# A change to a kernel

A Trainium2 kernel in Tile. Each change is traced through the code before it is run; then its result is given, and at the end why.

## The kernel

This version passes the check below.

~~~python
import collections
import types
from contextlib import ExitStack
import numpy as np
import concourse.bass as bass
import concourse.tile as tile
from concourse import mybir
from concourse._compat import with_exitstack
from concourse.masks import make_identity
F32 = mybir.dt.float32
F32R = mybir.dt.float32r
BF16 = mybir.dt.bfloat16
I32 = mybir.dt.int32
AF = mybir.ActivationFunctionType
ALU = mybir.AluOpType
AX = mybir.AxisListType
PSUM = bass.MemoryType.PSUM
P = 128
SEQ = 64
HEADS = 16
HD = 8
NT = 4
GT = NT * P
GB = GT // SEQ
NU = 2
SG = GB // NU
TU = SG * SEQ
NP = HEADS // 2
NPAIR = GB // 2
NC = NP // 2
HID = 512
NC4 = HID // P
SCALE = HD ** -0.5
BIG = 2.0 ** 100
NQ = 4
NK = HEADS // NQ
QUART = P // NK
R_PAD, R_MAX = 0, 49
R_STEP = 11
R_LAST = (3 * NK - 1) * R_STEP
R_RUN = 6
MQ = 16
MK = 32
LAG = 3
W_COLS = {
    0: dict(wq1=P, wk1=P, wv1=P, wo1=P, wq2=P, wk2=P, wv2=P, wo2=P, fc2=HID),
    1: dict(wq=P, wqr=P, wk=P, wkr=P, wv=P, wo=P),
}
W_COLS[2] = W_COLS[3] = W_COLS[0]
W_WIDTH = 4 * P + HID
W_PUT = {0: ("wq1", "wk1", "wq2", "wk2"), 1: ("wq", "wqr", "wk", "wkr")}
W_PUT[2] = W_PUT[3] = W_PUT[0]
W_KEPT = {n: [name for name in W_COLS[n] if name not in W_PUT[n]] for n in W_COLS}
COLS = ["L0_ln1_g", "L0_ln1_b", "L0_ln2_g", "L0_ln2_b", "L0_ln3_g", "L0_ln3_b", "L1_norm_w",
        "L2_g1", "L2_b1", "L2_g2", "L2_b2", "L3_bq1", "L3_bk1", "L3_bq2", "L3_bk2",
        "L3_bv1", "L3_bv2",
        *[f"L{n}_bf1_{c}" for n in (0, 2, 3) for c in range(NC4)]]
B_PUT = ("L3_bq1", "L3_bk1", "L3_bq2", "L3_bk2")
ROWS = ["L0_bo1", "L0_bo2", "L0_bf2", "L2_bo1", "L2_g1", "L2_b1", "L2_bo2", "L2_g2", "L2_b2", "L2_bf2",
        "L2_g3", "L2_b3", "L3_bo1", "L3_bo2", "L3_bf2"]
K_COS, K_SIN, K_CAUSAL, K_WIDTH = 0, 64, 128, 192
VO = 32
VW = 16
BUFS = dict(
    m=4, s=1, w=1, st=3, mv=3, rstd=3, xn=3, hT=3, ctx=3, t=2, mx=2, d=2, mt=2, ms=2, e=4, a=2, sums=2, inv=1, z=3, oT=2,
    mask_t=1, mask_q=1, mask_k=1, qk=4,
    qx=3, kx=2, v=2, mr=3,
)
LAID_OUT = ("qx", "kx", "v", "mr")
IN_TURN = [kind for kind in BUFS if kind != "m"]
class Buf:
    def __init__(self, kind=None):
        self.kind, self.writers, self.readers, self.users, self.t = kind, [], [], set(), None
class Part:
    def __init__(self, engine, us, run, block, form):
        self.engine, self.us, self.run, self.block, self.form = engine, us, run, block, form
        self.before, self.after = set(), []
class Plan:
    AFTER = dict(PE=0.3, DVE=0.15, ACT=0.15, POOL=0.15, SP=0.1)
    SWITCH, SAME, HURRY, HOLD_UP, DMA_LAG, KB_US, PERIOD, SAVED = 0.15, 3.0, 12.0, 0.4, 2.4, 350.0, 10.0, 3.0
    def __init__(self):
        self.parts, self.block, self.short = [], 0, []
    def add(self, engine, us, run, reads=(), writes=(), fresh=(), form=None, kb=0, hurry=False, lag=0.0):
        p = Part(engine, us, run, self.block, form)
        p.fresh, p.kb, p.hurry, p.lag = tuple(fresh), kb, hurry, lag
        for b in reads:
            p.before.update(b.writers)
        for b in writes:
            p.before.update(b.writers, b.readers)
        for b in reads:
            b.readers.append(p)
        for b in writes:
            if b.readers:
                b.writers, b.readers = [], []
            b.writers.append(p)
        for b in (*reads, *writes):
            if b.kind:
                b.users.add(p)
        p.before.discard(p)
        for q in p.before:
            q.after.append(p)
        self.parts.append(p)
        return p
    def end_of(self, block):
        return block * self.PERIOD - self.SAVED * sum(block > n for n in self.short)
    def length(self, p):
        return p.us + p.lag + (self.DMA_LAG + p.kb / self.KB_US if p.engine == "SP" else 0.0)
    def order(self):
        for p in reversed(self.parts):
            p.due = min([self.end_of(p.block), *(q.due - self.AFTER[p.engine] for q in p.after)]) - self.length(p)
        for n, p in enumerate(self.parts):
            p.key = p.due - (self.HURRY if p.hurry else 0.0), n
            p.waits, p.ready, p.held = len(p.before), 0.0, []
        free = {kind: [0.0] * n for kind, n in BUFS.items()}
        turn = {}
        for p in self.parts:
            p.need = collections.Counter(b.kind for b in p.fresh)
            p.turn = {}
            for kind in p.need:
                if kind in IN_TURN:
                    p.turn[kind] = turn.setdefault(kind, 0)
                    turn[kind] += 1
            for b in p.fresh:
                b.left, b.until = len(b.users), 0.0
                for q in b.users:
                    q.held.append(b)
        turn = dict.fromkeys(turn, 0)
        queues = {}
        for p in self.parts:
            if not p.waits:
                queues.setdefault(p.engine, []).append(p)
        engine_at, form_of, dma_at, now, out = {}, {}, 0.0, 0.0, []
        def begin_at(p):
            at = p.ready
            for kind, n in p.need.items():
                if p.turn.get(kind, turn.get(kind)) != turn.get(kind) or len(free[kind]) < n:
                    return None
                at = max(at, *free[kind][:n])
            return at
        while len(out) < len(self.parts):
            started, later = False, []
            for engine in list(queues):
                queue = queues[engine]
                if engine_at.get(engine, 0.0) > now + 1e-9:
                    later.append(engine_at[engine])
                    continue
                able, soon = [], []
                for p in queue:
                    at = begin_at(p)
                    if at is None:
                        continue
                    us = p.us + (self.SWITCH if p.form and p.form != form_of.get(engine) else 0.0)
                    key = p.key[0] - (self.SAME if p.form and p.form == form_of.get(engine) else 0.0), p.key[1]
                    if at <= now + 1e-9:
                        able.append((key, p, us))
                    else:
                        soon.append((at, key))
                        later.append(at)
                able.sort(key=lambda a: a[0])
                for key, p, us in able:
                    if any(k < key and at < now + us - self.HOLD_UP for at, k in soon):
                        continue
                    break
                else:
                    continue
                queue.remove(p)
                for kind in p.need:
                    if kind in turn:
                        turn[kind] += 1
                for b in p.fresh:
                    free[b.kind].pop(0)
                form_of[engine] = p.form or form_of.get(engine)
                p.at, p.us_ = now, us
                end = engine_at[engine] = now + us
                if engine == "SP":
                    dma_at = max(dma_at, end) + p.kb / self.KB_US
                    end = dma_at + self.DMA_LAG + p.lag
                for b in p.held:
                    b.left -= 1
                    b.until = max(b.until, end + self.AFTER[engine])
                    if not b.left:
                        free[b.kind].append(b.until)
                for q in p.after:
                    q.waits -= 1
                    q.ready = max(q.ready, end + (self.AFTER[engine] + (engine != "SP") * p.lag
                                                  if q.engine != engine or engine == "SP" else 0.0))
                    if not q.waits:
                        queues.setdefault(q.engine, []).append(q)
                out.append(p)
                started = True
            if not started:
                assert later, "the plan is stuck"
                now = min(later)
        self.span = now
        return out
@with_exitstack
def kernel_body(ctx, tc, x, ctxT, mask, w0, w1, w2, w3, f0, f2, f3, cols, rows, consts, factors, out):
    nc = tc.nc
    ng = x.shape[0] // GT
    cp = ctx.enter_context(tc.tile_pool(name="const", bufs=1))
    pools = {}
    for kind, n in BUFS.items():
        if kind in LAID_OUT:
            continue
        space = {"space": PSUM} if kind in ("m", "s", "w") else {}
        pools[kind] = ctx.enter_context(tc.tile_pool(name=f"p_{kind}", bufs=n, **space))
    def make(b, shape, dtype, name):
        b.t = pools[b.kind].tile(shape, dtype, tag=b.kind, name=name)
        return b.t
    x_dram = x.rearrange("(g t p) d -> g p t d", t=NT, p=P)
    out_dram = out.rearrange("(g t p) d -> g p t d", t=NT, p=P)
    xs = [cp.tile([P, NT, P], F32, tag=f"x{g}", name=f"x{g}") for g in range(ng)]
    col_sb = cp.tile([P, len(COLS)], F32, tag="cols", name="col_sb")
    col_put = cp.tile([P, len(B_PUT)], F32, tag="col_put", name="col_put")
    row_sb = cp.tile([P, len(ROWS) * P], F32, tag="rows", name="row_sb")
    const_sb = cp.tile([P, K_WIDTH], F32, tag="consts", name="const_sb")
    mask_i = cp.tile([P, SEQ], I32, tag="mask_i", name="mask_i")
    ws = [cp.tile([P, W_WIDTH], F32, tag=f"w{i}", name=f"w{i}") for i in range(2)]
    w_put = [cp.tile([P, 4, P], F32, tag=f"wp{i}", name=f"wp{i}") for i in range(2)]
    f_high, f_low = (cp.tile([P, HID], F32R, tag=f"f_{t}", name=f"f_{t}") for t in ("high", "low"))
    ident = cp.tile([P, P], F32, tag="ident", name="ident")
    ident_b = cp.tile([P, P], BF16, tag="ident_b", name="ident_b")
    nhalf = cp.tile([P, NT], F32, tag="nhalf", name="nhalf")
    wide = cp.tile([P, BUFS["kx"] + BUFS["qx"], NQ, GT], F32, tag="wide", name="wide")
    vbds = [cp.tile([P, NPAIR, HEADS, VO], F32, tag=f"v{i}", name=f"v{i}") for i in range(BUFS["v"])]
    minus = cp.tile([P, SEQ], BF16, tag="minus", name="minus")
    minus_row = cp.tile([P, 1], F32, tag="minus_row", name="minus_row")
    mrs = [cp.tile([P, NQ, TU], BF16, tag=f"mr{i}", name=f"mr{i}") for i in range(BUFS["mr"])]
    pad = cp.tile([P, SEQ], F32, tag="pad", name="pad")
    pick_q = cp.tile([SEQ, SEQ // MQ, P], BF16, tag="pick_q", name="pick_q")
    pick_k = cp.tile([SEQ, SEQ // MK, NK, MK], BF16, tag="pick_k", name="pick_k")
    self_sees = cp.tile([P, SEQ], F32, tag="self_sees", name="self_sees")
    plan = Plan()
    add = plan.add
    X = [Buf() for _ in range(ng)]
    W, WP = [Buf(), Buf()], [Buf(), Buf()]
    F, COL, COLP, CONST, MASKI, IDENT, IDENTB, PADS, MRS = (Buf() for _ in range(9))
    ROW = {name: Buf() for name in ROWS}
    MASKS = {"causal": Buf(), "self": Buf(), "cross": Buf()}
    PICKS = Buf()
    def wt(n, name):
        start = W_KEPT[n].index(name) * P
        return ws[n % 2][:, start:start + W_COLS[n][name]]
    def wp(n, name):
        return w_put[n % 2][:, W_PUT[n].index(name)]
    def load_weights(n, put):
        w = (w0, w1, w2, w3)[n]
        width, at = w.shape[1], 0
        for name, cols_in in W_COLS[n].items():
            if name.startswith("wo"):
                for h in range(2):
                    nc.sync.dma_start(
                        wt(n, name)[h * SEQ:(h + 1) * SEQ],
                        bass.AP(
                            tensor=w.tensor, offset=w.offset + at + h * P,
                            ap=[[VW * width, HEADS // 2], [width, HD], [1, P]],
                        ),
                    )
                at += 2 * P
            else:
                to = put.t[:, W_PUT[n].index(name)] if name in W_PUT[n] else wt(n, name)
                nc.sync.dma_start(to, w[:, at:at + cols_in])
                at += cols_in
    def put_weights(n, name, put):
        w = put.t[:, W_PUT[n].index(name)].rearrange("p (k h d) -> p k d h", k=NK, d=HD)
        to = wp(n, name).rearrange("p (k d h) -> p k d h", k=NK, d=HD)
        if name.startswith("wq"):
            nc.vector.tensor_scalar(to, w, SCALE, None, ALU.mult)
        else:
            nc.vector.tensor_copy(to, w)
    def plan_weights(n):
        put = Buf("xn")
        def load():
            make(put, [P, 4, P], F32, "put")
            load_weights(n, put)
        add("SP", 6.0, load, writes=[W[n % 2], put], fresh=[put], kb=700)
        for name in W_PUT[n]:
            add("DVE", 0.35, lambda name=name: put_weights(n, name, put), [put], [WP[n % 2]])
    def put_rows(to, of, width, per_head=True):
        step = of.ap[0][0]
        for k in range(NK):
            nc.sync.dma_start(to[k * QUART:(k + 1) * QUART], bass.AP(
                tensor=of.tensor, offset=of.offset + (k * QUART * step if per_head else 0),
                ap=[[step, HD], [HD * step if per_head else 0, NQ], [1, width]],
            ))
    def plan_mlp_weights(n):
        fc = Buf("xn")
        def load():
            nc.sync.dma_start(make(fc, [P, HID], F32, "fc"), {0: f0, 2: f2, 3: f3}[n])
        def terms():
            nc.vector.tensor_copy(f_high, fc.t)
            nc.vector.tensor_tensor(f_low, fc.t, f_high.bitcast(F32), ALU.subtract)
        add("SP", 0.45, load, writes=[fc], fresh=[fc], kb=256)
        add("DVE", 1.2, terms, [fc], [F])
    def col(name):
        i = COLS.index(name)
        return col_sb[:, i:i + 1]
    def row(name):
        i = ROWS.index(name)
        return row_sb[:, i * P:(i + 1) * P].unsqueeze(1).to_broadcast([P, NT, P])
    causal = const_sb[:, K_CAUSAL:K_CAUSAL + SEQ]
    by_seq = lambda m: m.unsqueeze(1).to_broadcast([P, GB, SEQ])
    rope_cos, rope_sin = (by_seq(const_sb[:, k:k + SEQ]) for k in (K_COS, K_SIN))
    masks = {
        name: (cp.tile([P, SEQ // MK, SEQ], BF16, tag=f"{name}_k", name=f"{name}_k"),
               cp.tile([P, SEQ // MQ, SEQ], BF16, tag=f"{name}_q", name=f"{name}_q"))
        for name in MASKS
    }
    def lay_out_picks():
        nc.vector.memset(pick_q, 0.0)
        row = pick_q.ap[0][0]
        for j in range(3):
            n = min(R_RUN, MQ - R_RUN * j)
            for b in range(SEQ // MQ):
                to = bass.AP(tensor=pick_q.tensor, offset=pick_q.offset + b * P + j * R_STEP + 1,
                             ap=[[row, SEQ], [3 * R_STEP, NK], [1, n]])
                at = MQ * b + R_RUN * j
                nc.vector.tensor_copy(to, ident[0:SEQ, at:at + n].unsqueeze(1).to_broadcast([SEQ, NK, n]))
        for b in range(SEQ // MK):
            nc.vector.tensor_copy(
                pick_k[:, b], ident[0:SEQ, MK * b:MK * (b + 1)].unsqueeze(1).to_broadcast([SEQ, NK, MK]))
    def plan_picks():
        pm = Buf("m")
        def turn():
            make(pm, [P, SEQ], F32, "pm")
            for b in range(SEQ // MQ):
                nc.tensor.matmul(pm.t, pick_q[:, b], ident_b[0:SEQ, 0:SEQ], start=b == 0, stop=b == SEQ // MQ - 1)
        def lay_out():
            for m in mrs:
                nc.vector.tensor_copy(
                    m.rearrange("p n (b q) -> p (n b) q", q=SEQ), pm.t.unsqueeze(1).to_broadcast([P, NQ * SG, SEQ]))
        add("DVE", 3.0, lay_out_picks, [IDENT], [PICKS])
        add("PE", 0.5, turn, [PICKS, IDENTB], [pm], [pm], "full")
        add("DVE", 2.6, lay_out, [pm], [MRS])
    def plan_mask(name, sees, reads):
        mt_, pm, pb, by_query, by_key = Buf("mask_t"), Buf("m"), Buf("m"), Buf("mask_q"), Buf("mask_k")
        def lay_out():
            m = make(mt_, [P, 2, SEQ], F32, "mask_t")
            nc.vector.tensor_scalar(m, sees.unsqueeze(1).to_broadcast([P, 2, SEQ]), 1.0, BIG, ALU.subtract, ALU.mult)
            nc.vector.tensor_copy(make(by_query, [P, SEQ], BF16, "mask_q"), m[:, 0, :])
        def turn():
            make(by_key, [P, SEQ], BF16, "mask_k")
            nc.tensor.transpose(make(pm, [P, P], F32, "pm"), mt_.t.rearrange("p e k -> p (e k)"), ident)
        def put():
            make(pb, [P, SEQ // MK + SEQ // MQ, SEQ], F32, "pb")
            for b in range(SEQ // MK):
                nc.tensor.matmul(pb.t[:, b], pick_k[:, b].rearrange("p k r -> p (k r)"), by_key.t[0:SEQ], start=True, stop=True)
            for b in range(SEQ // MQ):
                nc.tensor.matmul(pb.t[:, SEQ // MK + b], pick_q[:, b], by_query.t[0:SEQ], start=True, stop=True)
        def keep():
            nc.vector.tensor_copy(masks[name][0], pb.t[:, 0:SEQ // MK])
            nc.vector.tensor_scalar(masks[name][1], pb.t[:, SEQ // MK:], minus_row, None, ALU.subtract)
        add("DVE", 0.5, lay_out, reads, [mt_, by_query], [mt_, by_query])
        add("PE", 0.3, turn, [mt_, IDENT], [pm], [pm, by_key], "full")
        add("DVE", 0.3, lambda: nc.vector.tensor_copy(by_key.t, pm.t[:, 0:SEQ]), [pm], [by_key])
        add("PE", 0.6, put, [by_query, by_key, PICKS], [pb], [pb], "full")
        add("DVE", 0.8, keep, [pb, IDENT], [MASKS[name]])
    def lay_out_pads():
        nc.vector.tensor_copy(pad, mask_i)
        nc.vector.tensor_mul(self_sees, causal, pad)
    def plan_normalized(g, eps, rms=False):
        xg = xs[g]
        st, mv, rstd, xn = Buf("st"), Buf("mv"), Buf("rstd"), Buf("xn")
        def stats(ts):
            if ts[0] == 0:
                make(st, [P, NT, 6], F32, "st")
            for t in ts:
                nc.vector.bn_stats(st.t[:, t, :], xg[:, t, :])
        def gathered():
            make(mv, [P, NT, 2], F32, "mv")
            for t in range(NT):
                nc.vector.bn_aggr(mv.t[:, t, :], st.t[:, t, :])
        def spread():
            r = make(rstd, [P, NT], F32, "rstd")
            if rms:
                nc.gpsimd.tensor_tensor(r, mv.t[:, :, 0], mv.t[:, :, 0], ALU.mult)
                nc.gpsimd.tensor_tensor(r, r, mv.t[:, :, 1], ALU.add)
                nc.gpsimd.tensor_scalar(r, r, eps, None, ALU.add)
            else:
                nc.gpsimd.tensor_scalar(r, mv.t[:, :, 1], eps, None, ALU.add)
            nc.gpsimd.tensor_tensor(r, r, nhalf, ALU.pow)
        def scaled(ts):
            if ts[0] == 0:
                make(xn, [P, NT, P], F32, "xn")
            for t in ts:
                r = rstd.t[:, t:t + 1]
                if rms:
                    nc.vector.tensor_scalar(xn.t[:, t, :], xg[:, t, :], r, None, ALU.mult)
                else:
                    nc.vector.tensor_scalar(xn.t[:, t, :], xg[:, t, :], mv.t[:, t, 0:1], r, ALU.subtract, ALU.mult)
        for ts in ((0, 1), (2, 3)):
            add("DVE", 0.57, lambda ts=ts: stats(ts), [X[g]], [st], [st] if ts[0] == 0 else [])
        add("DVE", 0.65, gathered, [st], [mv], [mv])
        add("POOL", 1.7 if rms else 1.3, spread, [mv], [rstd], [rstd])
        add("DVE", 0.84, lambda: scaled((0, 1)), [X[g], mv, rstd], [xn], [xn])
        add("DVE", 0.84, lambda: scaled((2, 3)), [X[g], mv, rstd], [xn])
        return xn
    def plan_transposed(src, reads, dst, evacuate):
        pt = Buf("m")
        def turn():
            make(pt, [P, NT, P], F32, "pt")
            make(dst, [P, GT], F32, "turned")
            for t in range(NT):
                nc.tensor.transpose(pt.t[:, t, :], src()[:, t, :], ident)
        add("PE", 0.5, turn, [*reads, IDENT], [pt], [pt, dst], "full")
        add("ACT", 0.78, lambda: evacuate(dst.t, pt.t.rearrange("p t d -> p (t d)")), [pt], [dst])
    def plan_affine(g, xn, gain, bias):
        xg = xs[g]
        add("POOL", 1.28, lambda: nc.gpsimd.tensor_tensor(xg, xn.t, row(gain), ALU.mult), [xn, ROW[gain]], [X[g]])
        add("POOL", 1.28, lambda: nc.gpsimd.tensor_tensor(xg, xg, row(bias), ALU.add), [ROW[bias]], [X[g]])
    def plan_hidden(s, g, out_bias, kind="hT"):
        xg = xs[g]
        norm = s["norm"]
        if norm == "post_ln":
            xn = plan_normalized(g, s["post_eps"])
            plan_affine(g, xn, s["g"], s["b"])
        src, reads, xn = (lambda: xg), [X[g]], None
        if norm is not None:
            xn = plan_normalized(g, s["eps"], norm == "rms")
            src, reads = (lambda: xn.t), [xn]
        scale = col(s["g"]) if norm in ("ln", "rms", "post") and "g" in s else 1.0
        bias = col(s["b"]) if norm in ("ln", "post") and "b" in s else 0.0
        hT = Buf(kind)
        plan_transposed(src, [*reads, COL], hT,
                        lambda to, pt: nc.scalar.activation(to, pt, AF.Identity, scale=scale, bias=bias))
        if norm == "post":
            plan_affine(g, xn, s["g"], s["b"])
        if out_bias:
            add("POOL", 1.28, lambda: nc.gpsimd.tensor_tensor(xg, xg, row(out_bias), ALU.add), [ROW[out_bias]], [X[g]])
        return hT
    def in_sequences(a):
        return a.rearrange("p (b k) -> p b k", b=GB)
    def tokens_of(b):
        return slice(b * SEQ, (b + 1) * SEQ)
    def plan_operand(side, both, n, w, wr, src, bias=None, pad_by=None):
        a, b, r = Buf("m"), Buf("m"), Buf("t")
        to = lambda: both.t[:, side]
        def project(out, w, i, first=False):
            if first and i == 0:
                for pm in (a, b) if wr is not None else (a,):
                    make(pm, [P, GT], F32, "pm")
                if side == 0:
                    make(both, [P, 2, GT], F32, "qk")
                if wr is not None:
                    make(r, [P, GT], F32, "t")
            half = slice(i * TU, (i + 1) * TU)
            nc.tensor.matmul(out.t[:, half], w, src.t[:, half], start=True, stop=True)
        mine = Buf()
        done = lambda: both.users.add(plan.parts[-1])
        fresh = [a, *([both] if side == 0 else []), *([b, r] if wr is not None else [])]
        for i in range(2):
            add("PE", 0.48, lambda i=i: project(a, w, i, True), [src, WP[n % 2]], [a, r, both], [] if i else fresh, "full")
        if wr is not None:
            for i in range(2):
                add("PE", 0.48, lambda i=i: project(b, wr, i), [src, WP[n % 2]], [b, r], form="full")
            add("DVE", 0.7, lambda: nc.vector.tensor_tensor(
                in_sequences(to()), in_sequences(a.t), rope_cos, ALU.mult), [a, CONST], [mine])
            done()
            add("DVE", 0.7, lambda: nc.vector.tensor_tensor(
                in_sequences(r.t), in_sequences(b.t), rope_sin, ALU.mult), [b, CONST], [r])
            add("POOL", 1.28, lambda: nc.gpsimd.tensor_tensor(to(), to(), r.t, ALU.add), [r], [mine])
        elif pad_by is not None:
            add("DVE", 0.7, lambda: nc.vector.tensor_tensor(
                in_sequences(to()), in_sequences(a.t), by_seq(pad_by), ALU.mult), [a, PADS], [mine])
        elif bias is not None:
            add("ACT", 0.7, lambda: nc.scalar.activation(to(), a.t, AF.Identity, bias=bias), [a, COLP], [mine])
        else:
            add("ACT", 0.6, lambda: nc.scalar.copy(to(), a.t), [a], [mine])
        done()
        return mine
    counts = dict(kx=0, qx=0, v=0, mr=0)
    def next_of(kind):
        i = counts[kind] % BUFS[kind]
        counts[kind] += 1
        return i
    def plan_spread(both, k, q):
        kx, qx, placed = Buf("kx"), Buf("qx"), Buf()
        def place():
            i, j = next_of("kx"), BUFS["kx"] + next_of("qx")
            kx.t, qx.t = wide[:, i], wide[:, j]
            row = wide.ap[0][0]
            for h in range(NQ):
                to = bass.AP(
                    tensor=wide.tensor, offset=wide.offset + h * row + i * NQ * GT + h * GT,
                    ap=[[NQ * row, QUART], [(j - i) * NQ * GT, 2], [1, GT]],
                )
                nc.sync.dma_start(to, both.t[h::NQ])
        add("SP", 2.5, place, [k, q, both], [placed, kx, qx], [kx, qx], kb=512)
        return kx, qx
    def quarter(k, rows=QUART):
        return slice(k * QUART, k * QUART + rows)
    def score_steps(f, kp, to):
        both = [(i, c) for i in range(2) for c in range(2)]
        if f.mask:
            for b in range(SEQ // MK):
                keys = slice(b * MK, (b + 1) * MK)
                for i, c in both:
                    row = quarter(2 * kp + i)
                    yield (to[c * SEQ:(c + 1) * SEQ, i].rearrange("p t n k -> p (t n) k")[:, :, keys], masks[f.mask][0][row, b],
                           ident_b[row, row].unsqueeze(1).to_broadcast([QUART, 2 * NQ, MK]), b == 0, False)
                yield 1
        for t in range(2):
            for i, c in both:
                row, tokens = quarter(2 * kp + i), tokens_of(SG * f.u + 2 * t + c)
                yield (to[c * SEQ:(c + 1) * SEQ, i, t], f.both.t[row, 1, tokens], f.kx.t[row, :, tokens],
                       not f.mask, t == 1 or not f.mask)
            yield 4
    def weight_steps(f, kp, to):
        both = [(i, c) for i in range(2) for c in range(2)]
        for b in range(SEQ // MQ if f.mask else 1):
            queries = slice(b * MQ, (b + 1) * MQ) if f.mask else slice(None)
            for i, c in both:
                row = quarter(2 * kp + i)
                yield (to[c * SEQ:(c + 1) * SEQ, i].rearrange("p h n q -> p n h q")[:, :, :, queries],
                       masks[f.mask][1][row, b] if f.mask else minus[row],
                       f.mr.t[row].rearrange("p n (h c q) -> p c n h q", h=2, c=2)[:, c, :, :, queries], b == 0, False)
            yield 0.5 if f.mask else 2
        for h in range(2):
            for i, c in both:
                row, tokens = quarter(2 * kp + i), tokens_of(SG * f.u + 2 * h + c)
                yield (to[c * SEQ:(c + 1) * SEQ, i, h], f.both.t[row, 0, tokens], f.qx.t[row, :, tokens], False, h == 1)
            yield 4
    turns = Buf()
    def plan_pair(new, old):
        for step in range(2):
            sc, sw = Buf("s"), Buf("w")
            kn, ko = step, 1 - step
            def run(new=new, old=old, step=step, sc=sc, sw=sw, kn=kn, ko=ko):
                steps = []
                if new:
                    make(sc, [P, 2, 2, NQ, SEQ], F32, "sc")
                    if step == 0:
                        make(new.mx, [P, NU, NK, NQ], F32, "mx")
                    steps.append(score_steps(new, kn, sc.t))
                if old:
                    make(sw, [P, 2, 2, NQ, SEQ], F32, "sw")
                    if step == 0:
                        for e in old.es:
                            make(e, [P, 2, 2, NQ, SEQ], F32, "e")
                    steps.append(weight_steps(old, ko, sw.t))
                done = [0] * len(steps)
                while steps:
                    i = done.index(min(done))
                    for m in steps[i]:
                        if not isinstance(m, tuple):
                            done[i] += m
                            break
                        nc.tensor.matmul(m[0], m[1], m[2], start=m[3], stop=m[4])
                    else:
                        del steps[i], done[i]
            reads, writes, fresh, us = [], [turns], [], 0.1
            if new:
                reads += [new.both, new.kx, *new.given]
                writes += [sc]
                fresh += [sc, *([new.mx] if step == 0 else [])]
                us += 0.45
            if old:
                reads += [old.both, old.qx, old.mr, *old.given]
                writes += [sw]
                fresh += [sw, *(old.es if step == 0 else [])]
                us += 0.55
            plan.block = (old or new).block
            add("PE", us, run, reads, writes, fresh, "quarters", hurry=True)
            if new:
                plan.block = new.block
                add("DVE", 1.25, lambda sc=sc, kn=kn: nc.vector.tensor_reduce(
                    new.mx.t[:, :, 2 * kn:2 * kn + 2].rearrange("p t k h -> p k t h"), sc.t, AX.X, ALU.max
                ), [sc], [new.mx], hurry=True)
            if old:
                plan.block = old.block
                add("ACT", 1.02, lambda sw=sw, ko=ko: nc.scalar.activation(
                    old.es[ko].t.rearrange("p i h n q -> p (i h n q)"), sw.t.rearrange("p i h n q -> p (i h n q)"), AF.Exp
                ), [sw], [old.es[ko]], hurry=True)
        if new:
            plan.block = new.block
            plan_maxima(new)
        if old:
            plan.block = old.block
            plan_averages(old)
    def plan_maxima(f):
        d, mt, pmx, ms = Buf("d"), Buf("mt"), Buf("m"), Buf("ms")
        def split():
            make(mt, [P, NU, NK, 3, NQ], BF16, "mt")
            make(d, [P, NU, NK, NQ], F32, "d")
            to = [mt.t[:, :, :, i] for i in range(3)]
            nc.gpsimd.tensor_copy(to[0], f.mx.t)
            nc.gpsimd.tensor_tensor(d.t, f.mx.t, to[0], ALU.subtract)
            nc.gpsimd.tensor_copy(to[1], d.t)
            nc.gpsimd.tensor_tensor(to[2], d.t, to[1], ALU.subtract)
        def turn():
            make(pmx, [3 * HEADS, NU, P], BF16, "pmx")
            make(ms, [3 * HEADS, TU], BF16, "ms")
            for t in range(NU):
                nc.tensor.transpose(pmx.t[:, t, :], mt.t[:, t].rearrange("p k i h -> p (k i h)"), ident_b)
        def place():
            f.mr.t = mrs[next_of("mr")]
            nc.sync.dma_start(f.mr.t[0:R_LAST + 1:R_STEP], ms.t)
        add("POOL", 1.0, split, [f.mx], [mt, d], [mt, d])
        add("PE", 0.15, turn, [mt, IDENTB], [pmx], [pmx, ms], "maxima")
        add("ACT", 0.37, lambda: nc.scalar.copy(ms.t, pmx.t.rearrange("p t q -> p (t q)")), [pmx], [ms])
        add("SP", 0.87, place, [ms, MRS], [f.mr], [f.mr], kb=60)
    def plan_averages(f):
        av = Buf("m")
        a = f.a
        def average(part):
            if part[0] == 0:
                make(av, [P, NQ, P], F32, "av")
                if f.u == 0:
                    make(a, [P, NQ, NU, P], F32, "a")
            for i in part:
                for h in range(2):
                    for j in range(NQ):
                        n = NQ * i + j
                        v = n % 2 * NP + n // 2 % NC * 2 + n // 2 // NC
                        nc.tensor.matmul(
                            av.t[j * VO:(j + 1) * VO, i, h * SEQ:(h + 1) * SEQ],
                            f.vbd.t[:, 2 * f.u + h, v], f.es[i // 2].t[:, i % 2, h, j], start=True, stop=True,
                        )
        for part in ((0, 1), (2, 3)):
            add("PE", 0.43, lambda part=part: average(part), [*f.es, f.vbd], [av, a],
                [av, *([a] if f.u == 0 else [])] if part[0] == 0 else [], "averages")
        add("ACT", 0.6, lambda: nc.scalar.copy(a.t[:, :, f.u], av.t), [av], [a])
        if f.u == NU - 1:
            plan_out(f.s, f.g, a)
    def plan_divided(a):
        z, sums, inv, oT, moved, gathered, spread_ = Buf("z"), Buf("sums"), Buf("inv"), Buf("oT"), Buf(), Buf(), Buf()
        def move(part):
            if part[0] == 0:
                make(z, [P, 4, TU], F32, "z")
            for i in part:
                nc.sync.dma_start(z.t[i * QUART:(i + 1) * QUART], a.t[:, i].rearrange("p u t -> p (u t)"))
        def gather():
            nc.sync.dma_start(make(sums, [P, GT // HD], F32, "sums"), z.t[0::HD, 2:4])
        def scatter():
            nc.sync.dma_start(make(inv, [P, 2, TU], F32, "inv")[0::HD], sums.t)
        def spread():
            nc.sync.dma_start(z.t[:, 2:4], inv.t.rearrange("p c t -> p (c t)")[0::HD].unsqueeze(1).to_broadcast([HEADS, HD, GT]))
        def divide():
            make(oT, [P, NT, 2, SEQ], F32, "oT")
            x, r = (z.t[:, k:k + 2].rearrange("p c (t q) -> p c t q", t=NT) for k in (0, 2))
            nc.gpsimd.tensor_tensor(oT.t.rearrange("p t c q -> p c t q"), x, r, ALU.mult)
        for part in ((0, 1), (2, 3)):
            add("SP", 1.25, lambda part=part: move(part), [a], [z, moved], [z] if part[0] == 0 else [], kb=256, lag=1.0)
        add("SP", 0.65, gather, [moved], [sums, gathered], [sums], kb=32, lag=1.0)
        z.users.add(plan.parts[-1])
        add("DVE", 0.55, lambda: nc.vector.reciprocal(sums.t, sums.t), [gathered], [sums])
        add("SP", 0.65, scatter, [sums], [inv], [inv], kb=32, lag=1.0)
        add("SP", 0.65, spread, [inv], [z, spread_], kb=256, lag=1.5)
        add("POOL", 1.28, divide, [z, spread_], [oT], [oT], lag=2.0)
        return oT
    def plan_values(s, src):
        pv, vbd = Buf("m"), Buf("v")
        wv = wt(s["layer"], s["wv"])
        def project(part):
            if part[0] == 0:
                make(pv, [P, NPAIR, HEADS, HD], F32, "pv")
                vbd.t = vbds[next_of("v")]
            for i in part:
                nc.tensor.matmul(
                    pv.t[:, i].rearrange("p n d -> p (n d)"), src.t[:, i * P:(i + 1) * P], wv, start=True, stop=True)
        def place(c):
            half = slice(c * SEQ, (c + 1) * SEQ)
            nc.scalar.copy(vbd.t[half, :, :, c::4], pv.t[half])
        for part in ((0, 1), (2, 3)):
            add("PE", 0.44, lambda part=part: project(part), [src, W[s["layer"] % 2]], [pv, vbd],
                [pv, vbd] if part[0] == 0 else [], "full")
        for c in range(2):
            add("ACT", 1.08, lambda c=c: place(c), [pv], [vbd])
        return vbd
    def plan_close(s, g, po):
        def close():
            nc.vector.tensor_tensor(xs[g], po.t, xs[g], ALU.add)
        add("DVE", 0.7, close, [po], [X[g]])
        if s.get("last"):
            add("SP", 0.45, lambda: nc.sync.dma_start(out_dram[g], xs[g]), [X[g]], kb=256)
    def plan_out(s, g, a):
        oT, po = plan_divided(a), Buf("m")
        wo = wt(s["layer"], s["wo"])
        def project(ts):
            if ts[0] == 0:
                make(po, [P, NT, P], F32, "po")
            for t in ts:
                nc.tensor.matmul(po.t[:, t, :], oT.t[:, t].rearrange("p c q -> p (c q)"), wo, start=True, stop=True)
        for ts in ((0, 1), (2, 3)):
            add("PE", 0.48, lambda ts=ts: project(ts), [oT, W[s["layer"] % 2]], [po], [po] if ts[0] == 0 else [], "full")
        plan_close(s, g, po)
    def plan_value_bias(i):
        bv, pb = Buf("mask_t"), Buf("m")
        def spread():
            nc.vector.tensor_copy(make(bv, [P, P], F32, "bv"), col(f"L3_bv{i}").to_broadcast([P, P]))
        def fold():
            b = ROWS.index(f"L3_bo{i}") * P
            nc.vector.tensor_tensor(row_sb[:, b:b + P], row_sb[:, b:b + P], pb.t, ALU.add)
        add("DVE", 0.3, spread, [COL], [bv], [bv])
        add("PE", 0.5, lambda: nc.tensor.matmul(
            make(pb, [P, P], F32, "pb"), bv.t, wt(3, f"wo{i}"), start=True, stop=True), [bv, W[1]], [pb], [pb], "full")
        add("DVE", 0.4, fold, [pb], [ROW[f"L3_bo{i}"]])
    def plan_attention(s, g):
        n, src = s["layer"], None
        if s["cross"]:
            src = Buf("ctx")
            add("SP", 0.45, lambda: nc.sync.dma_start(
                make(src, [P, GT], F32, "ctx"), ctxT[:, g * GT:(g + 1) * GT]), writes=[src], fresh=[src], kb=256)
        hT = plan_hidden(s, g, s.get("bo"))
        src = src or hT
        turned = lambda name: wp(n, s[name]) if name in s else None
        bias = lambda name: col_put[:, B_PUT.index(s[name]):B_PUT.index(s[name]) + 1] if name in s else None
        a, both = Buf("a"), Buf("qk")
        k = plan_operand(0, both, n, wp(n, s["wk"]), turned("wkr"), src, bias("bk"), pad if s["mask"] == "cross" else None)
        q = plan_operand(1, both, n, wp(n, s["wq"]), turned("wqr"), hT, bias("bq"))
        kx, qx = plan_spread(both, k, q)
        vbd = plan_values(s, src)
        block = plan.block
        given = [MASKS[s["mask"]], IDENTB] if s["mask"] else []
        given.append(MRS)
        for u in range(NU):
            f = types.SimpleNamespace(
                s=s, g=g, u=u, block=block, mask=s["mask"], both=both, kx=kx, qx=qx, vbd=vbd, a=a,
                given=[k, q, *given], mx=Buf("mx"), mr=Buf("mr"), es=[Buf("e"), Buf("e")],
            )
            halves_on.append(f)
            plan_pair(f, halves_on.popleft() if len(halves_on) > LAG else None)
    halves_on = collections.deque()
    def finish_attention():
        while halves_on:
            plan_pair(None, halves_on.popleft())
    def plan_mlp(s, g):
        n = s["layer"]
        plan.short.append(plan.block)
        hT = plan_hidden(s, g, s["bf2"], "t")
        high, low, po = Buf("hT"), Buf("ctx"), Buf("m")
        fc2 = wt(n, "fc2")
        def terms():
            make(high, [P, GT], F32R, "high")
            make(low, [P, GT], F32R, "low")
            nc.vector.tensor_copy(high.t, hT.t)
            nc.vector.tensor_tensor(low.t, hT.t, high.t.bitcast(F32), ALU.subtract)
        add("DVE", 1.3, terms, [hT], [high, low], [high, low])
        hs, parts = [Buf("e"), Buf("e")], []
        for i, h in enumerate(hs):
            pm = Buf("sw"[i])
            def first(i=i, pm=pm, h=h):
                make(pm, [P, 2, GT], F32, "pm")
                make(h, [P, 2, GT], F32, "h")
                for c in range(2):
                    at = (2 * i + c) * P
                    for j, (f, b) in enumerate(((f_low, high), (f_high, low), (f_high, high))):
                        nc.tensor.matmul(pm.t[:, c], f[:, at:at + P], b.t, start=j == 0, stop=j == 2)
            add("PE", 1.42, first, [high, low, F], [pm, h], [pm, h], "full")
            for c in range(2):
                parts.append(Buf())
                add("ACT", 0.7, lambda i=i, c=c, pm=pm, h=h: nc.scalar.activation(
                    h.t[:, c], pm.t[:, c], s["act"], bias=col(f"L{n}_bf1_{2 * i + c}")), [pm], [parts[-1]])
                h.users.add(plan.parts[-1])
        def second(k):
            if k == 0:
                make(po, [P, NT, P], F32, "po")
            for t in range(NT):
                nc.tensor.matmul(
                    po.t[:, t, :], hs[k // 2].t[:, k % 2, t * P:(t + 1) * P], fc2[:, k * P:(k + 1) * P],
                    start=k == t == 0, stop=k == NC4 - 1 and t == NT - 1,
                )
        for k in range(NC4):
            add("PE", 0.92, lambda k=k: second(k), [parts[k], W[n % 2]], [po], [po] if k == 0 else [], "full")
            hs[k // 2].users.add(plan.parts[-1])
        def close():
            nc.vector.tensor_tensor(xs[g], po.t, xs[g], ALU.add)
        add("DVE", 0.7, close, [po], [X[g]])
        if s.get("last"):
            add("SP", 0.45, lambda: nc.sync.dma_start(out_dram[g], xs[g]), [X[g]], kb=256)
    first = dict(wq="wq1", wk="wk1", wv="wv1", wo="wo1", cross=False)
    second = dict(wq="wq2", wk="wk2", wv="wv2", wo="wo2", cross=True)
    stages = [
        dict(layer=0, **first, norm="ln", eps=1e-5, g="L0_ln1_g", b="L0_ln1_b", mask="causal", bo="L0_bo1"),
        dict(layer=0, **second, norm="ln", eps=1e-5, g="L0_ln2_g", b="L0_ln2_b", mask=None, bo="L0_bo2"),
        dict(layer=0, act=AF.Gelu, norm="ln", eps=1e-5, g="L0_ln3_g", b="L0_ln3_b", bf2="L0_bf2", last=False),
        dict(layer=1, wq="wq", wqr="wqr", wk="wk", wkr="wkr", wv="wv", wo="wo", cross=True, rope=True,
             norm="rms", eps=1e-6, g="L1_norm_w", mask=None),
        dict(layer=2, **first, norm=None, mask="self", bo="L2_bo1"),
        dict(layer=2, **second, norm="post", eps=1e-5, g="L2_g1", b="L2_b1", mask="cross", bo="L2_bo2"),
        dict(layer=2, act=AF.Gelu, norm="post", eps=1e-5, g="L2_g2", b="L2_b2", bf2="L2_bf2", last=False),
        dict(layer=3, **first, norm="post_ln", post_eps=1e-6, eps=1e-6, g="L2_g3", b="L2_b3", mask=None,
             bq="L3_bq1", bk="L3_bk1", bo="L3_bo1"),
        dict(layer=3, **second, norm="ln", eps=1e-6, mask=None,
             bq="L3_bq2", bk="L3_bk2", bo="L3_bo2"),
        dict(layer=3, act=AF.Gelu_apprx_tanh, norm="ln", eps=1e-6, bf2="L3_bf2", last=True),
    ]
    stages = stages[STAGES]
    stages[-1]["last"] = True
    make_identity(nc, ident)
    nc.gpsimd.memset(nhalf, -0.5)
    nc.vector.tensor_copy(ident_b, ident)
    for i in range(BUFS["kx"] + BUFS["qx"]):
        (nc.gpsimd if i % 2 else nc.vector).memset(wide[:, i], 0.0)
    for v in vbds:
        nc.gpsimd.memset(v, 0.0)
        for c in range(2):
            nc.gpsimd.memset(v[c * SEQ:(c + 1) * SEQ, :, :, 2 + c:3 + c], 1.0)
    plan.block = -2
    add("SP", 0.45, lambda: nc.sync.dma_start(xs[0], x_dram[0]), writes=[X[0]], kb=256)
    add("SP", 0.45, lambda: nc.sync.dma_start(col_sb, cols), writes=[COL], kb=60)
    plan_weights(stages[0]["layer"])
    plan.block = -1
    nc.vector.tensor_reduce(minus_row, ident[:, 0:R_LAST + 1:R_STEP], AX.X, ALU.add)
    nc.vector.tensor_scalar(minus, minus_row.to_broadcast([P, SEQ]), -1.0, None, ALU.mult)
    def load_constants():
        nc.sync.dma_start(const_sb[:, K_CAUSAL:], consts[:, K_CAUSAL:K_WIDTH])
        put_rows(const_sb[:, K_COS:K_CAUSAL], consts[:, K_COS:K_CAUSAL], K_CAUSAL, False)
        nc.sync.dma_start(mask_i, mask.to_broadcast([P, SEQ]))
        i = COLS.index(B_PUT[0])
        put_rows(col_put, cols[:, i:i + len(B_PUT)], len(B_PUT))
    def scale_bias():
        for i in (0, 2):
            nc.vector.tensor_scalar(col_put[:, i:i + 1], col_put[:, i:i + 1], SCALE, None, ALU.mult)
    add("SP", 0.5, load_constants, writes=[CONST, MASKI, COLP], kb=200)
    add("DVE", 0.4, scale_bias, [COLP], [COLP])
    plan_picks()
    plan_mask("causal", causal, [CONST])
    plan.block = 1
    add("SP", 0.45, lambda: nc.sync.dma_start(row_sb, rows.to_broadcast([P, len(ROWS) * P])), writes=list(ROW.values()), kb=960)
    plan.block = 6
    add("DVE", 0.6, lay_out_pads, [CONST, MASKI], [PADS])
    plan_mask("self", self_sees, [PADS])
    plan_mask("cross", pad, [PADS])
    block = 1
    for n, s in enumerate(stages):
        if n and stages[n - 1]["layer"] != s["layer"]:
            plan.block = block - 6
            plan_weights(s["layer"])
        if s["layer"] == 3 and "act" not in s and not s["cross"]:
            plan.block = block - 2
            for i in (1, 2):
                plan_value_bias(i)
        if "act" in s:
            finish_attention()
            plan.block = block - 3
            plan_mlp_weights(s["layer"])
        for g in range(ng):
            if n == 0 and g:
                plan.block = block - 2
                add("SP", 0.45, lambda g=g: nc.sync.dma_start(xs[g], x_dram[g]), writes=[X[g]], kb=256)
            plan.block = block
            (plan_mlp if "act" in s else plan_attention)(s, g)
            block += 1
    finish_attention()
    for p in plan.order():
        p.run()
STAGES = slice(None)
def _tail(a):
    return a.reshape(NC4, P, -1).transpose(1, 0, 2).reshape(P, -1)
def _turned(w):
    return w.reshape(HEADS, 2, HD // 2, -1)[:, ::-1].reshape(P, -1)
def _by_half(w):
    out = np.zeros((NU, NC, 2, VW, w.shape[1]), w.dtype)
    out[:, :, :, :HD] = w.reshape(NU, NC, 2, HD, -1)
    return out.reshape(NU, P, -1).transpose(1, 0, 2).reshape(P, -1)
def _by_head_of_pair():
    return np.arange(P).reshape(2, NC, 2, HD).transpose(2, 1, 0, 3).reshape(-1)
def _constants():
    f = np.float32
    half = HD // 2
    inv = (f(1.0) / f(10000.0) ** (np.arange(half, dtype=f) / f(half))).astype(f)
    ang = (np.arange(SEQ, dtype=f)[None, :] * inv[:, None]).astype(f)
    of = np.arange(P) % HD
    cos = np.cos(ang).astype(f)[of % half]
    sin = np.sin(ang).astype(f)[of % half] * np.where(of < half, f(-1), f(1))[:, None]
    causal = np.tile(np.tril(np.ones((SEQ, SEQ), f)), (2, 1))
    spread = np.zeros((P, NU, 2 * NC, VW), f)
    for c in range(2 * NC):
        for h in range(NU):
            spread[NU * c + h:3 * HEADS:HEADS, h, c, :HD] = 1
    return np.ascontiguousarray(np.concatenate([cos, sin, causal, spread.reshape(P, -1)], axis=1).astype(f))
def _factors():
    one, minus_one = 0x3F80, 0xBF80
    keys = np.zeros((P, 2, TU), np.uint16)
    for e in range(2):
        keys[R_MAX + 3 * e:R_MAX + 3 * e + 3, e] = minus_one
    queries = np.zeros((P, TU), np.uint16)
    queries[R_PAD] = one
    return np.ascontiguousarray(np.concatenate([keys.reshape(P, -1), queries], axis=1)).view(np.float32)
def _arrays(inputs):
    a = {k: np.asarray(v) for k, v in inputs.items()}
    L = [{k[len(f"L{n}_xattn_"):]: v for k, v in a.items() if k.startswith(f"L{n}_xattn_")} for n in range(4)]
    cat = lambda *parts: np.ascontiguousarray(np.concatenate(parts, axis=1))
    wv = lambda w: w[:, _by_head_of_pair()]
    wo = _by_half
    q, k, v = np.split(L[0]["w_qkv"].T, 3, axis=1)
    k2, v2 = np.split(L[0]["w_kv"].T, 2, axis=1)
    w0 = cat(q, k, wv(v), wo(L[0]["w_prj1"].T), L[0]["w_q"].T, k2, wv(v2), wo(L[0]["w_prj2"].T),
             _tail(L[0]["w_fc2"].T))
    q, k, v = L[1]["Wq"], L[1]["Wkv"][:P], L[1]["Wkv"][P:]
    w1 = cat(q.T, _turned(q).T, k.T, _turned(k).T, wv(v.T), wo(L[1]["Wo"].T))
    q, k, v = np.split(L[2]["Wqkv"], 3, axis=1)
    w2 = cat(q, k, wv(v), wo(L[2]["Wo1"]), L[2]["Wq"], L[2]["Wk"], wv(L[2]["Wv"]), wo(L[2]["Wo2"]),
             _tail(L[2]["W2"]))
    q, k, v = np.split(L[3]["Wqkv"], 3, axis=1)
    k2, v2 = np.split(L[3]["Wkv"], 2, axis=1)
    w3 = cat(q, k, wv(v), wo(L[3]["Wos"]), L[3]["Wq"], k2, wv(v2), wo(L[3]["Woc"]), _tail(L[3]["W2"]))
    f0, f2, f3 = (np.ascontiguousarray(w) for w in (L[0]["w_fc1"].T, L[2]["W1"], L[3]["W1"]))
    v = {f"L0_{k}": L[0][k] for k in ("ln1_g", "ln1_b", "ln2_g", "ln2_b", "ln3_g", "ln3_b")}
    v["L0_bo1"], v["L0_bo2"], v["L0_bf2"] = L[0]["b_prj1"], L[0]["b_prj2"], L[0]["b_fc2"]
    v["L1_norm_w"] = L[1]["norm_w"]
    v |= {f"L2_{k}": L[2][k] for k in ("g1", "b1", "g2", "b2", "g3", "b3", "bo1", "bo2", "bf2")}
    v["L3_bq1"], v["L3_bk1"], v["L3_bv1"] = np.split(L[3]["bqkv"], 3)
    v["L3_bq2"] = L[3]["bq"]
    v["L3_bk2"], v["L3_bv2"] = np.split(L[3]["bkv"], 2)
    for i in (1, 2):
        v[f"L3_bv{i}_0"], v[f"L3_bv{i}_1"] = _by_half(v[f"L3_bv{i}"][:, None]).T
    v["L3_bo1"], v["L3_bo2"], v["L3_bf2"] = L[3]["bos"], L[3]["boc"], L[3]["b2"]
    for n, b in ((0, L[0]["b_fc1"]), (2, L[2]["bf1"]), (3, L[3]["b1"])):
        v |= {f"L{n}_bf1_{c}": b[c * P:(c + 1) * P] for c in range(NC4)}
    x = a["x"]
    return {
        "x": np.ascontiguousarray(x.reshape(-1, P)),
        "ctxT": np.ascontiguousarray(a["ctx_1024"].reshape(-1, P).T),
        "mask": np.ascontiguousarray(a["mask_1xS2_if1"]),
        "w0": w0, "w1": w1, "w2": w2, "w3": w3, "f0": f0, "f2": f2, "f3": f3,
        "cols": np.ascontiguousarray(np.stack([v[k] for k in COLS], axis=1)),
        "rows": np.ascontiguousarray(np.concatenate([v[k] for k in ROWS])[None, :]),
        "consts": _constants(), "factors": _factors(),
    }
def _program(arrays):
    import concourse.bacc as bacc
    nc = bacc.Bacc("TRN2", target_bir_lowering=False, num_devices=1)
    args = [
        nc.dram_tensor(f"in_{k}_dram", v.shape, mybir.dt.from_np(v.dtype), kind="ExternalInput").ap()
        for k, v in arrays.items()
    ]
    args.append(nc.dram_tensor("out_0_dram", arrays["x"].shape, F32, kind="ExternalOutput").ap())
    with tile.TileContext(nc) as tc, tc.manual_schedule():
        kernel_body(tc, *args)
    return nc
def kernel(**inputs):
    from concourse.bass_utils import run_bass_kernel_spmd as run
    arrays = _arrays(inputs)
    nc = _program(arrays)
    r = run(nc, [{f"in_{k}_dram": v for k, v in arrays.items()}], core_ids=[0])
    return r.results[0]["out_0_dram"].reshape(inputs["x"].shape)
~~~

## The check

Each version is built for the chip and then run in the instruction-level simulator with its race detector on. The run must end, and the outputs must be finite and agree with the reference within bounds. A version can fail by a data race, a semaphore race, a deadlock, NaN or inf, wrong values, a read of memory that it has not written, or a refusal by the build. The simulator fills memory that was never written with NaN and refuses most reads of bytes that still belong to an earlier tile. Tile gives a tile its slot at its first write; tiles of one tag take their slots in the order in which the code first writes them, while other ready work may be reordered; a deadlock over slots is found when the kernel is built.

## Change 1, to the kernel above

~~~diff
--- before.py
+++ after.py
@@ -38,6 +38,7 @@
 R_PAD, R_MAX = 0, 49
 R_STEP = 11
 R_LAST = (3 * NK - 1) * R_STEP
+AHEAD = 3
 R_RUN = 6
 MQ = 16
 MK = 32
@@ -221,6 +222,7 @@
     ident = cp.tile([P, P], F32, tag="ident", name="ident")
     ident_b = cp.tile([P, P], BF16, tag="ident_b", name="ident_b")
     nhalf = cp.tile([P, NT], F32, tag="nhalf", name="nhalf")
+    zero = cp.tile([P, 1], F32, tag="zero", name="zero")
     wide = cp.tile([P, BUFS["kx"] + BUFS["qx"], NQ, GT], F32, tag="wide", name="wide")
     vbds = [cp.tile([P, NPAIR, HEADS, VO], F32, tag=f"v{i}", name=f"v{i}") for i in range(BUFS["v"])]
     minus = cp.tile([P, SEQ], BF16, tag="minus", name="minus")
@@ -709,6 +711,7 @@
         k = plan_operand(0, both, n, wp(n, s["wk"]), turned("wkr"), src, bias("bk"), pad if s["mask"] == "cross" else None)
         q = plan_operand(1, both, n, wp(n, s["wq"]), turned("wqr"), hT, bias("bq"))
         kx, qx = plan_spread(both, k, q)
+        begun.append(kx)
         vbd = plan_values(s, src)
         block = plan.block
         given = [MASKS[s["mask"]], IDENTB] if s["mask"] else []
@@ -721,6 +724,7 @@
             halves_on.append(f)
             plan_pair(f, halves_on.popleft() if len(halves_on) > LAG else None)
     halves_on = collections.deque()
+    begun = []
     def finish_attention():
         while halves_on:
             plan_pair(None, halves_on.popleft())
@@ -789,17 +793,18 @@
     stages[-1]["last"] = True
     make_identity(nc, ident)
     nc.gpsimd.memset(nhalf, -0.5)
+    nc.gpsimd.memset(zero, 0.0)
     nc.vector.tensor_copy(ident_b, ident)
     for i in range(BUFS["kx"] + BUFS["qx"]):
-        (nc.gpsimd if i % 2 else nc.vector).memset(wide[:, i], 0.0)
+        nc.scalar.copy(wide[:, i].rearrange("p n t -> p (n t)"), zero.to_broadcast([P, NQ * GT]))
     for v in vbds:
         nc.gpsimd.memset(v, 0.0)
         for c in range(2):
             nc.gpsimd.memset(v[c * SEQ:(c + 1) * SEQ, :, :, 2 + c:3 + c], 1.0)
     plan.block = -2
-    add("SP", 0.45, lambda: nc.sync.dma_start(xs[0], x_dram[0]), writes=[X[0]], kb=256)
+    add("SP", 0.45, lambda: nc.sync.dma_start(xs[0], x_dram[0]), writes=[X[0]], kb=500)
+    plan_weights(stages[0]["layer"])
     add("SP", 0.45, lambda: nc.sync.dma_start(col_sb, cols), writes=[COL], kb=60)
-    plan_weights(stages[0]["layer"])
     plan.block = -1
     nc.vector.tensor_reduce(minus_row, ident[:, 0:R_LAST + 1:R_STEP], AX.X, ALU.add)
     nc.vector.tensor_scalar(minus, minus_row.to_broadcast([P, SEQ]), -1.0, None, ALU.mult)
@@ -817,7 +822,7 @@
     plan_picks()
     plan_mask("causal", causal, [CONST])
     plan.block = 1
-    add("SP", 0.45, lambda: nc.sync.dma_start(row_sb, rows.to_broadcast([P, len(ROWS) * P])), writes=list(ROW.values()), kb=960)
+    add("SP", 0.5, lambda: nc.sync.dma_start(row_sb, rows.to_broadcast([P, len(ROWS) * P])), [WP[0]], list(ROW.values()), kb=2000)
     plan.block = 6
     add("DVE", 0.6, lay_out_pads, [CONST, MASKI], [PADS])
     plan_mask("self", self_sees, [PADS])
@@ -838,7 +843,8 @@
         for g in range(ng):
             if n == 0 and g:
                 plan.block = block - 2
-                add("SP", 0.45, lambda g=g: nc.sync.dma_start(xs[g], x_dram[g]), writes=[X[g]], kb=256)
+                add("SP", 0.45, lambda g=g: nc.sync.dma_start(xs[g], x_dram[g]), begun[max(0, g - AHEAD):][:1] if g > 1 else [],
+                    [X[g]], kb=500)
             plan.block = block
             (plan_mlp if "act" in s else plan_attention)(s, g)
             block += 1
~~~

### Trace

1. The hunks, in order.
   - `AHEAD = 3` is a new Python constant.
   - `zero` is a new `[P, 1]` fp32 constant tile, tag `zero`.
   - `begun.append(kx)` records the plan buffer of each block's `kx`, and `begun = []` creates the list.
   - `zero` gets a GpSimd memset. The five slices `wide[:, i]` are now cleared by ScalarE copies instead of alternating VectorE and GpSimd memsets.
   - The first `x` load has another `kb`. The `cols` load is now added after `plan_weights`.
   - The `rows` load now reads `WP[0]` in the plan and has new `us` and `kb`.
   - Loads of `xs[g]` with g > 1 now read one `kx` buffer in the plan, and their `kb` is 500.

2. Names. Are `begun` and `AHEAD` bound before use? `plan_attention` uses `begun` as a closure variable. `begun = []` runs when the function body passes it, before `for n, s in enumerate(stages)` makes the first call. `AHEAD` is at module level. Both are bound.

3. Space. `zero` holds 4 bytes per partition. The xs total depends on `x.shape[0]`, which is not printed, so no full total can be formed. Growth is a few bytes, with at most some padding.

4. The clearing of `wide`. The destination `wide[:, i]` is [128, 4, 512], contiguous in its free dimensions, so `"p n t -> p (n t)"` gives [128, 2048]. The source is `zero.to_broadcast([P, NQ * GT])`, also [128, 2048], with step 0. `minus_row.to_broadcast([P, SEQ])` has the same form. 2048 elements lie below ScalarE's 64K free limit for SBUF, and both operands are fp32 in SBUF starting at partition 0. The copy is legal for that engine.

5. Who writes `zero` before the copy reads it? `nc.gpsimd.memset(zero, 0.0)` is issued earlier in program order and covers all 128 partitions. Both accesses go through the tile, so Tile records the read after write and adds the cross-engine wait. All five slices, i = 0..4, are still cleared, so the zero blocks that the matmuls read as padding are finite.

6. Clearing against placing. `place` writes `wide` through a hand-built `bass.AP` with `tensor=wide.tensor`. Could it overtake the ScalarE clear? The clears are emitted before `plan.order()` runs anything, and they touch the same tensor handle. The writer's engine changed, not the recorded overlap, so the write-after-write edge remains for slots i (0, 1) and j (2, 3, 4).

7. The order of `cols` and weights. Every gain or bias use in `plan_hidden` goes through `plan_transposed(src, [*reads, COL], ...)`, and `plan_value_bias` reads `COL`. The MLP activation uses `col(f"L{n}_bf1_...")` with reads of only `[pm]`. Can it be emitted before `col_sb` is loaded? Its `pm` needs `high` and `low`, which need `hT`, whose evacuation reads `COL`. That chain closes it. The `xn` turn is unaffected: `put` of layer 0 is still the first `xn` buffer added.

8. The `rows` load. At its add, `WP[0].writers` holds the four puts of layer 0, since `plan_weights(stages[0]["layer"])` came earlier. Puts do not need `ROW`, so there is no cycle. The load's first consumer, the `L0_bo1` add on GpSimd, names `ROW[out_bias]` and is added later. When layer 2 is planned, its first put takes the readers of `WP[0]`, the rows load among them, into `before`; that load is long ready. `writes` is now passed positionally as the fifth argument, which matches `add(engine, us, run, reads, writes)`.

9. The gated x loads, by index. At g = 1 the list is `[]`. At g = 2, `begun` has two entries and `begun[0:][:1]` is kx0. At g = 3, `max(0, 0)` gives kx0 again. At g = 4 it is kx1; at g = 7, kx4. `begun` then holds g entries, so g - 3 exists. Later stages have n > 0 and skip the load.

10. Does this gate jam the plan? `Buf("kx")` has a kind, so `b.users.add(p)` makes the load a user: slot kx0 is not freed until loads 2 and 3 have been started. Block 2's `place` needs a free `kx`, so it needs load 2 or 3. Both loads wait only for kx0's writer, `place` of block 0, and have no fresh buffers. In general load g waits on `place` g-3, and `place` g-1 waits for the release of kx(g-3), hence for load g. The chain runs only from lower blocks to higher ones. The assertion "the plan is stuck" is not reached by it.

11. Can the extra user make the plan release slots out of order, so that `place` 2 takes physical slot 0 (`counts % 2`) while block 0's scores are not yet emitted? Scores of all blocks are chained by `turns`, so kx1's release follows block 1's scores, which follow block 0's. If kx1 were freed while load 3 still held kx0, slot 0's true readers would already have been emitted, since the x load does not touch `wide`. Tile then orders the overwrite after them.

12. A hardware deadlock from the new emission order? Emission is one linear order in which readers follow writers, and `xs[g]` is written by its load before its first reader because every use names `X[g]`. Waits point backwards in that order. A pool buffer is reissued only after its declared users have been started, and `b.users` covers the real ones checked: `both` through `done()`, `z` through explicit adds, MLP `h` likewise, `put` and `fc` through their reads. The new durations can shift the order, yet those edges hold for any order.

13. PSUM. No hunk touches a PSUM operand or matmul flag. A shifted order is still covered by Tile's same-bank serialisation between engines within a tensor, and two live tiles get distinct banks.

14. Remaining: `us` and `kb` values enter only `length` and the simulated times, so they alter order and no data.

15. Weighing. No fault was found. The riskiest new access is the ScalarE broadcast clear of `wide` just before the DMAs write into it; the earlier memset of `zero` and the tracked overlap on `wide` close it. Next is the kx hold on x loads, closed by the forward-only chain in step 10. A residual chance lies in the changed plan order. The forecast is that the version passes.

Verdict before the run: it passes the check (chance of passing: 90 in 100).

### Result

The version passed the check. It also gave the right result on a Trainium2 chip.

## Why change 1 passed

A near version read memory that it had not written, or went out of bounds:

~~~text
RuntimeError: Attempt to read data for sbuf tensor row_sb_150 (id: 24) accessed memory that's uninitialized
~~~

From that version to this one:

~~~diff
--- before.py
+++ after.py
@@ -822,4 +822,6 @@
     plan_picks()
     plan_mask("causal", causal, [CONST])
+    plan.block = 1
+    add("SP", 0.5, lambda: nc.sync.dma_start(row_sb, rows.to_broadcast([P, len(ROWS) * P])), [WP[0]], list(ROW.values()), kb=2000)
     plan.block = 6
     add("DVE", 0.6, lay_out_pads, [CONST, MASKI], [PADS])
@@ -846,8 +848,4 @@
             plan.block = block
             (plan_mlp if "act" in s else plan_attention)(s, g)
-            if n == g == 0:
-                plan.block = 2
-                add("SP", 0.5, lambda: nc.sync.dma_start(row_sb, rows.to_broadcast([P, len(ROWS) * P])), begun,
-                    list(ROW.values()), kb=2000)
             block += 1
     finish_attention()
~~~

The easiest place to break is the `row_sb` load, whose `add` is what moved between the near version and this one. `Plan.add` gives a reader only the writers already recorded: `p.before.update(b.writers)`. So the rule, from the code, is that a load must be added before its first reader. Here the load is added before `for n, s in enumerate(stages)`, so `ROW["L0_bo1"].writers` already holds it when `plan_hidden` of block 0 adds the GpSimd sum that reads `row(out_bias)`. Its new read, `[WP[0]]`, makes it wait only for the four puts of layer 0, none of which reads `ROW`.

The near version added the load after `plan_attention(s, g)` at `n == g == 0`. The sum then found no writers. The late load even took that sum into its `before`, through `p.before.update(b.writers, b.readers)`, so the sum had to be emitted first. The message names `row_sb` as uninitialized; the reader is likely that `L0_bo1` sum, since the message names no instruction.

The other edits hold too. `zero` is set before the ScalarE copies read it, and all five slices of `wide` are cleared before `plan.order()` emits any `place`. Each gated x load waits only for an earlier block's `place`, so no cycle closes, although from g = 3 on `place` g-1 waits in turn for load g. The version also gave the right result on the chip.

The trace in hindsight. Step 8 decided it: the `L0_bo1` sum "names `ROW[out_bias]` and is added later".

Step 7 is false in "Every gain or bias use in `plan_hidden` goes through `plan_transposed`": `plan_affine` and the `out_bias` sum use `row(...)` under `ROW`. Its "whose evacuation reads `COL`" is wrong for the plan: `plan_transposed` gives `COL` to the PE turn, and the ScalarE evacuation reads only `[pt]`, so it follows the `cols` load through that turn.

Step 10 is false in "so it needs load 2 or 3": freeing kx0 takes both loads 2 and 3; the alternative, kx1, takes load 4. Its "The chain runs only from lower blocks to higher ones" is false too: from g = 3 on, load g belongs to a higher block than the `place` g-1 that it holds back, and there is no cycle because load g itself waits only for an earlier `place`.

Step 12's "readers follow writers" holds only where the writer was added first, as the near version shows. Step 3 left the space total open because `x.shape[0]` is not printed; the build settles that. The run also settles the doubts about the ScalarE clears and the gated loads.

To carry over. When a load's `add` is moved in a plan that derives edges from add order, find the first reader of each buffer that it writes and check that the load is still added before it; a load added later is ordered after that reader.
